# A change to a kernel

A Trainium2 kernel in raw Bass. Each change is traced through the code before it is run; then its result is given, and at the end why.

## The inputs

From the reference program:

~~~python
kernel_name = 'mk_adj_resnorm_d2_adj_128_91160b'
_drawn_inputs = setup_inputs
def setup_inputs(seed: int = 0):
    np.random.seed(seed)
    _w = jnp.asarray
    def _rec_inputs():
        import jax
        import jax.numpy as jnp
        _gk = jax.random.key(seed)
        x = -0.000929 + 1 * jax.random.normal(jax.random.fold_in(_gk, 1), (8192, 128), jnp.float32)
        _a = jax.random.bernoulli(jax.random.fold_in(_gk, 2), 0.000976562, (8192, 8192))
        adj = _a.astype(jnp.int32)
        return x, adj
    x, adj = _rec_inputs()
    def _L0_gnn_setup():
        import jax, jax.numpy as jnp
        import numpy as np
        from jax import lax
        N = 8192
        D = 128
        CHUNK = 128
        key = jax.random.key(seed)
        k1, k2 = jax.random.split(key)
        x = jax.random.normal(k1, (N, D), dtype=jnp.float32)
        adj = jax.random.randint(k2, (N, N), 0, 2, dtype=jnp.int32)
        return {'x': x, 'adj': adj}
    _L0_gnn_all = _L0_gnn_setup()
    _L0_gnn_in = {k: v for k, v in _L0_gnn_all.items() if k in ()}
    del _L0_gnn_all
    def _L1_gnn_setup():
        import jax, jax.numpy as jnp
        import numpy as np
        N = 8192
        D_IN = 128
        D_HID = 256
        D_OUT = 128
        key = jax.random.key(seed)
        k_x, k_a, k0, k1, k2, k3 = jax.random.split(key, 6)
        x = jax.random.normal(k_x, (N, D_IN), dtype=jnp.float32)
        adj_matrix = jax.random.randint(k_a, (N, N), 0, 2, dtype=jnp.int32)
        s0 = 1.0 / np.sqrt(D_IN)
        s1 = 1.0 / np.sqrt(D_HID)
        w_self_0 = jax.random.uniform(k0, (D_HID, D_IN), jnp.float32, -s0, s0)
        w_neigh_0 = jax.random.uniform(k1, (D_HID, D_IN), jnp.float32, -s0, s0)
        w_self_1 = jax.random.uniform(k2, (D_OUT, D_HID), jnp.float32, -s1, s1)
        w_neigh_1 = jax.random.uniform(k3, (D_OUT, D_HID), jnp.float32, -s1, s1)
        return {'x': x, 'adj_matrix': adj_matrix, 'w_self_0': w_self_0, 'w_neigh_0': w_neigh_0, 'w_self_1': w_self_1, 'w_neigh_1': w_neigh_1}
    _L1_gnn_all = _L1_gnn_setup()
    _L1_gnn_in = {k: v for k, v in _L1_gnn_all.items() if k in ('w_self_0', 'w_neigh_0', 'w_self_1', 'w_neigh_1', )}
    del _L1_gnn_all
    return {
        "x": x,
        "adj": adj,
        "L1_gnn_w_self_0": _L1_gnn_in["w_self_0"],
        "L1_gnn_w_neigh_0": _L1_gnn_in["w_neigh_0"],
        "L1_gnn_w_self_1": _L1_gnn_in["w_self_1"],
        "L1_gnn_w_neigh_1": _L1_gnn_in["w_neigh_1"],
    }
def setup_inputs(seed=0):
    import zlib
    import numpy as np
    out = dict(_drawn_inputs(seed))
    spreads = {}
    factors = {}
    for name, (base, spread) in spreads.items():
        noise = np.random.default_rng([zlib.crc32(name.encode()), seed]).standard_normal(out[name].shape)
        drawn = base * np.exp(spread * noise) if base else spread * noise
        out[name] = jnp.asarray(drawn.astype(out[name].dtype))
    for name, factor in factors.items():
        out[name] = (out[name] * factor).astype(out[name].dtype)
    return out
~~~

## The kernel

This version passes the check below. Parts that the changes do not touch are left out, as marked.

~~~python
import concourse.bass as bass
from concourse import mybir
from contextlib import ExitStack
def graph_max_then_sum_layers(nc, x, adj, w_self_0, w_neigh_0, w_self_1, w_neigh_1, out):
    fp32 = mybir.dt.float32
    bf16 = mybir.dt.bfloat16
    fp16 = mybir.dt.float16
    fp8 = mybir.dt.float8e4
    i32 = mybir.dt.int32
    u32 = mybir.dt.uint32
    u16 = mybir.dt.uint16
    ALU = mybir.AluOpType
    ACT = mybir.ActivationFunctionType
    AX = mybir.AxisListType
    N, D = x.shape
# ... lines 16 to 18 left out
    NT = N // P
    ST = 8
    NG = NT // ST
    GR = ST * P
    WB = 16
    NW = N // WB
    WT = P // WB
    GB = NG // 4
    GS = GB * GR
    NWS = (N - GS) // WB
# ... lines 29 to 41 left out
    X_SCALE = 4096.0
# ... lines 43 to 52 left out
    class Chain:
        def __init__(self, eng, sem):
            self.eng, self.sem, self.n = eng, sem, 0
# ... lines 56 to 59 left out
        def wait(self, n=None):
            if self.n:
                self.eng.wait_ge(self.sem, self.n if n is None else n)
        def restart(self):
            if self.n:
                self.wait()
                self.eng.sem_clear(self.sem)
            self.n = 0
    def after(eng, sem, value, first):
        if not isinstance(value, int) or value > 0:
            eng.wait_ge(sem, value)
    with ExitStack() as whole:
# ... lines 72 to 80 left out
        adj_t_bits = sb("adj_t_bits", [P, NT, NWS], u16)
        feat_hi = sb("feat_hi", [P, NT, D], fp16)
        feat_lo = sb("feat_lo", [P, NT, D], fp16)
# ... lines 84 to 87 left out
        BANKS = 8
        OB = 2
        NP = NT // 2
        BPB = WB // BANKS
        CH = 4
        CR = CH * P
        NC = NT // CH
        neigh_t = adj_rows[0][:, :].bitcast(fp32)
        open_bits = [adj_rows[1][:, :].bitcast(u16)[:, i * 2 * WB * HWD:(i + 1) * 2 * WB * HWD].rearrange("p (o b w) -> p o b w", o=2, b=WB) for i in range(OB)]
        bank = [pb(f"bank{i}", [P, 512], fp32) for i in range(BANKS)]
# ... lines 98 to 104 left out
        zero_row = sb("zero_row", [1, D], fp32)
        flag = sb("flag", [P, 1], fp32)
        flag_all = sb("flag_all", [P, 1], fp32)
        flag_word = sb("flag_word", [P, 1], i32)
        waits = {e: sem(f"waits_{n}") for n, e in enumerate((nc.tensor.engine, nc.scalar.engine, nc.gpsimd.engine, nc.vector.engine, nc.sync.engine))}
        def stand_apart(eng):
            eng.sem_inc(waits[eng.engine], 1)
# ... lines 112 to 186 stand in the diff
        sum_stored = [sem(f"sum_stored{i}") for i in range(MB)]
        def gather_sums(pool, rnd, g, table):
            def store_sum(s):
                pool.wait_ge(sums_reduced, rnd * ST + s + 1)
                pool.indirect_dma_start(sum_dram, bass.IndirectOffsetOnAxis(ap=sum_lists[:, s, C_ROW:C_ROW + 1], axis=0),
                                        near_max[s % MB][:, :], None, bounds_check=GS - 1, oob_is_err=False).then_inc(sum_stored[s % MB], 16)
            pool.dma_start(sum_lists[:, :, :], group_rows(list_dram, g)).then_inc(sum_lists_in, 16)
# ... lines 194 to 210 left out
        def place_slots(dve, v, rnd):
            dve.wait_ge(sum_lists_in, (rnd + 1) * 16)
            v(nc.vector.tensor_tensor(spare_slots[:, :, :], slot_number[:, :].unsqueeze(1).to_broadcast([P, ST, TOP]),
                                      sum_lists[:, :, C_DEG:C_DEG + 1].to_broadcast([P, ST, TOP]), ALU.is_ge))
            v.wait()
            v(nc.vector.scalar_tensor_tensor(sum_at[:, :, :], spare_slots[:, :, :], float(N), sum_lists[:, :, 0:TOP], ALU.mult, ALU.max))
            v.wait()
            dve.sem_inc(sum_at_ready, 1)
        def reduce_sum(dve, v, rnd, s):
            dve.wait_ge(sum_landed[s], (rnd + 1) * CAPS[s] * 16)
            if rnd * (ST // MB) + s // MB:
                dve.wait_ge(sum_stored[s % MB], (rnd * (ST // MB) + s // MB) * 16)
            v(nc.vector.tensor_reduce(near_max[s % MB][:, :], gathered[:, G_AT[s]:G_AT[s] + CAPS[s], :].rearrange("p k d -> p d k"), AX.X, ALU.add))
            v.wait()
            dve.sem_inc(sums_reduced, 1)
# ... lines 226 to 239 left out
        with ExitStack() as stage:
# ... lines 241 to 275 left out
            x_nat = [f[:, NT - ST:NT, :].bitcast(fp32).rearrange("p s (h d) -> p (s h d)", h=1).rearrange("p (s d) -> p s d", d=D)
                     for f in (feat_hi, feat_lo)]
# ... lines 278 to 286 left out
            pt = [bank[4 + i][:, 0:NT * WT] for i in range(2)]
# ... lines 288 to 318 left out
            def _(sync):
                def group(u):
                    for t in range(ST):
                        after(sync, words_t_ready, u * ST + t - 1, u)
                        after(sync, deg_ready, u * ST + t - 1, u)
                        sync.dma_start(adj_rows[t % 2][:, :], adj[bass.ds((u * ST + t) * P, P), :]).then_inc(adj_landed[t % 2], 16)
                group(0)
                if NG > 1:
                    with sync.Fori(1, NG) as u:
                        group(u)
            @block.tensor
            def _(pe):
# ... lines 331 to 335 left out
                def group(u, sorted_group):
                    for t in range(ST):
                        if t == KEYS_AT and sorted_group is not None:
                            keys(sorted_group)
                        by_byte = adj_rows[t % 2][:, :].bitcast(fp8)
                        by_word = by_byte.rearrange("p (c k b) -> p c k b", k=WB, b=4)
                        by_block = by_byte.rearrange("p (j q b) -> p j q b", q=P, b=4)
                        pe.wait_ge(adj_landed[t % 2], (u * (ST // 2) + t // 2 + 1) * 16)
                        after(pe, words_read, u * ST + t - WORD_BANKS + 1, u)
                        stand_apart(pe)
                        for k in range(WB):
                            last = nc.tensor.matmul(pw[t % WORD_BANKS], row_pack[:, k, :], by_word[:, :, k, 0], start=(k == 0), stop=(k == WB - 1))
                        last.then_inc(words_ready, 1)
                        after(pe, words_t_read, u * ST + t - 1, u)
                        stand_apart(pe)
                        for j in range(NT):
                            last = nc.tensor.matmul(pt[t % 2][:, j * WT:(j + 1) * WT], by_block[:, j, :, 0], col_pack[:, :], start=True, stop=True)
                        last.then_inc(words_t_ready, 1)
                group(0, None)
                if NG > 1:
                    with pe.Fori(1, NG) as u:
                        group(u, u - 1)
# ... lines 358 to 367 stand in the diff
            def _(act):
                a = Chain(act, act_own)
                act.wait_ge(const_a, 1)
                def root(norm):
                    act.wait_ge(var_ready, norm + 1)
                    nc.scalar.activation(std[:, :], moments[:, :, 1], ACT.Sqrt, bias=eps[:, :]).then_inc(std_ready, 1)
                def group(u, norm):
                    for t in range(ST):
                        act.wait_ge(adj_landed[t % 2], (u * (ST // 2) + t // 2 + 1) * 16)
                        if t == 0:
                            after(act, deg_read, u, u)
                        stand_apart(act)
                        for c in range(DEG_PARTS):
                            if a.n >= 2:
                                a.wait(a.n - 1)
                            a(nc.scalar.activation(deg_junk[c % 2][:, :], adj_rows[t % 2][:, c * DP:(c + 1) * DP], ACT.Square,
                                                   bias=deg_bias[:, :], accum_out=deg_parts[:, t, c:c + 1], saturate=False))
                        a.wait()
                        act.sem_inc(deg_ready, 1)
                        act.wait_ge(words_t_ready, u * ST + t + 1)
                        at = (u * ST + t) * WT - (0 if isinstance(u, int) and u < GB else NW - NWS)
                        nc.scalar.activation(adj_t_bits[:, :, bass.ds(at, WT)],
                                             pt[t % 2].rearrange("p (j w) -> p j w", w=WT), ACT.Copy).then_inc(words_t_read, 1)
                        if t == NORM_AT and norm is not None:
                            root(norm)
                    a.restart()
                for u in range(min(3, NG)):
                    group(u, None)
                if NG > 3:
                    with act.Fori(3, NG) as u:
# ... lines 398 to 405 stand in the diff
                pool.wait_ge(pool_own, 1)
                pool.affine_select(out=ident[:, :], in_=ident[:, :], compare_op=ALU.not_equal, fill=1.0, base=0,
                                   pattern=[[-1, P]], channel_multiplier=1).then_inc(pool_own, 1)
                pool.memset(ones[:, :], 1.0).then_inc(pool_own, 1)
                for k in range(WB):
                    pool.memset(pow2[:, k:k + 1], 2.0 ** (k + FP8_ONE)).then_inc(pool_own, 1)
                for s in range(ST):
# ... lines 413 to 446 left out
                def load_lists(u, par):
                    pool.wait_ge(records_stored, (u + 1) * ST * 16)
                    stand_apart(pool)
                    if not isinstance(u, int) or u > 1:
# ... lines 451 to 469 left out
                def group(u, par, before, stored, following):
                    for s in range(ST):
                        if s == LATE and following:
                            store_lists(u + 1)
                        gather(u, s, par)
                        if s < 2:
                            if before is not None:
                                store_max(before, ST - 2 + s, 1 - par)
                        else:
# ... lines 479 to 485 stand in the diff
                    if following:
                        copy_degrees(u + 1, 1 - par)
                for t in (x1_dram, g_dram):
                    pool.dma_start(t[N:N + 1, :], zero_row[:, :]).then_inc(zero_stored, 16)
                store_lists(0)
                load_lists(0, 0)
                copy_degrees(0, 0)
                group(0, 0, None, None, True)
                if NG > 2:
                    group(1, 1, 0, None, True)
                    if NG > 4:
                        with pool.Fori(1, NG // 2 - 1) as pair:
                            for par in range(2):
                                u = pair * 2 + par
                                group(u, par, u - 1, u - 2, True)
                    group(NG - 2, 0, NG - 3, NG - 4, True)
                group(NG - 1, 1, NG - 2, NG - 3 if NG > 2 else None, False)
                for s in range(ST - 2, ST):
                    store_max(NG - 1, s, 1)
                store_x1(NG - 2)
                load_natural(NG - 1)
                store_x1(NG - 1)
                pool.wait_ge(x1_stored, NG * 16)
                pool.wait_ge(zero_stored, 32)
                if GB:
                    gather_sums(pool, 0, 0, x1_dram)
            @block.vector
            def _(dve):
# ... lines 514 to 516 left out
                v(TT(row_pack[:, :, :], ident[:, :].unsqueeze(1).to_broadcast([P, WB, P]),
                     pow2[:, :].unsqueeze(2).to_broadcast([P, WB, P]), ALU.mult))
                v(TT(col_terms[:, :, :], ident[:, :].rearrange("p (m k) -> p m k", k=WB),
                     pow2[:, :].unsqueeze(1).to_broadcast([P, WT, WB]), ALU.mult))
# ... lines 521 to 524 left out
                v(nc.vector.tensor_reduce(col_sum[:, :], col_terms[:, :, :], AX.X, ALU.add))
# ... lines 526 to 545 left out
                def neighbours(u):
                    dve.wait_ge(deg_ready, (u + 1) * ST)
                    v(nc.vector.tensor_reduce(deg[:, :], deg_parts[:, :, :], AX.X, ALU.add))
# ... lines 549 to 552 left out
                    v(TS(base[:, :, :], word_at[:, :, :], float(WB), float(1 - 127), ALU.mult, ALU.add))
# ... lines 554 to 561 left out
                    v(TT(cand[:, :, :, :], cand[:, :, :, :].bitcast(u32), base[:, :, :].unsqueeze(2).to_broadcast([P, ST, LEVELS, TOP]), ALU.add))
                    v.wait()
                    v(STT(cand[:, :, :, :], bit[:, :, :, :], 0.0, cand[:, :, :, :], ALU.is_gt, ALU.mult))
# ... lines 565 to 575 left out
                    v(TS(deg[:, :], deg[:, :], -DEG_BASE, 8.0, ALU.add, ALU.mult))
                    v.wait()
                    v(nc.vector.tensor_reduce(listed[:, :], near_on[:, :, :], AX.X, ALU.add))
                    v.wait()
                    v(TT(over[:, :], deg[:, :], listed[:, :], ALU.not_equal))
                    v(TS(key[:, :], deg[:, :], 64.0, float(GR), ALU.min, ALU.mult))
                    v.wait()
                    v(nc.vector.tensor_reduce(over1[:, :], over[:, :], AX.X, ALU.max))
                    v(TT(key[:, :], key[:, :], local_rowf[:, :], ALU.add))
                    v.wait()
                    v(TT(flag[:, :], flag[:, :], over1[:, :], ALU.max))
                def sort_rows(u):
                    for half in range(2):
# ... lines 589 to 591 left out
                        v(TT(key_diag[:, :, :], ident[:, :].unsqueeze(1).to_broadcast([P, n, P]),
                             key[:, half * n:half * n + n].unsqueeze(2).to_broadcast([P, n, P]), ALU.mult))
                        v.wait()
                        dve.sem_inc(diag_ready, 1)
                    v(TS(near_on[:, :, :], near_on[:, :, :], -1.0, 1.0, ALU.mult, ALU.add))
                    v.wait()
                    v(TT(near_on[:, :, :], near_on[:, :, :], near[:, :, 0:1].to_broadcast([P, ST, TOP]), ALU.mult))
                    v.wait()
                    v(TT(near[:, :, :], near[:, :, :], near_on[:, :, :], ALU.add))
# ... lines 601 to 604 left out
                    v(TS(record[:, :, 0:TOP], near[:, :, :], -1.0, None, ALU.add))
# ... lines 606 to 609 left out
                    for t in range(ST):
                        for half in range(2):
                            v(TS(rank_junk[:, half * GR // 2:(half + 1) * GR // 2], pk[half], key[:, t:t + 1],
                                 0.0 if half == 0 else rank[:, t:t + 1], ALU.is_gt, ALU.add, accum_out=rank[:, t:t + 1]))
# ... lines 614 to 616 left out
                    v(TT(rank[:, :], rank[:, :], global_row[:, :], ALU.add))
# ... lines 618 to 620 left out
                    v(TS(global_row[:, :], global_row[:, :], float(GR), None, ALU.add))
                    dve.sem_inc(records_ready, 1)
                def reduce_max(u, s):
# ... lines 624 to 634 left out
                    v(TS(near_max[s % MB][:, :], near_max[s % MB][:, :], has_near[:, s:s + 1], None, ALU.mult))
                    v.wait()
                    dve.sem_inc(max_ready, 1)
                def take_moments(u):
                    dve.wait_ge(nat_landed, (u + 1) * 48)
                    for half in range(2):
                        part = m_nat[:, half * ST // 2:(half + 1) * ST // 2, :]
                        v(TT(part, part, x_nat[half], ALU.add))
# ... lines 643 to 650 left out
                def scale_rows(u):
# ... lines 652 to 654 left out
                    for s in range(ST):
                        v(TS(m_nat[:, s, :], m_nat[:, s, :], moments[:, s, 0:1], rstd[:, s:s + 1], ALU.subtract, ALU.mult))
                    v.wait()
                    dve.sem_inc(x1_ready, 1)
                    hi = feat_hi[:, bass.ds(u * ST, ST), :]
                    v(TS(hi, m_nat[:, :, :], X_SCALE, None, ALU.mult))
                    v.wait()
                    v(STT(feat_lo[:, bass.ds(u * ST, ST), :], m_nat[:, :, :], X_SCALE, hi, ALU.mult, ALU.subtract))
                    v.wait()
                    dve.sem_inc(feat_ready["a"], 1)
                def normalise(u):
                    take_moments(u)
                    scale_rows(u)
                def group(u, late, reduced, normed):
                    turns = {1: ((late, 3),), 2: ((late, 4),), 5: ((late, 5),), 6: ((late, 6),), 7: ((late, 7),)}
                    def reduce_if(g, s):
                        if g is not None:
                            reduce_max(g, s)
                    for t in range(ST):
                        extract(u, t)
                        if t == NORM_AT - 2 and normed is not None:
                            take_moments(normed)
                        if t == NORM_AT - 1 and normed is not None:
                            scale_rows(normed)
                        for turn in turns.get(t, ()):
                            reduce_if(*turn)
                    neighbours(u)
                    reduce_if(reduced, 0)
                    sort_rows(u)
                    reduce_if(reduced, 1)
                    reduce_if(reduced, 2)
                    v.restart()
                v.restart()
                group(0, None, None, None)
                group(1, None, 0, None)
                if NG > 2:
                    group(2, 0, 1, None)
# ... lines 692 to 730 stand in the diff
        with nc.Block() as block:
            @block.gpsimd
            def _(pool):
                pool.partition_all_reduce(flag_all[:, :], flag[:, :], P, bass.bass_isa.ReduceOp.max).then_inc(flag_reduced, 1)
            @block.vector
            def _(dve):
                dve.wait_ge(flag_reduced, 1)
# ... lines 738 to 741 left out
        def general(eng):
            return eng.value_load(flag_word[0:1, 0:1], min_val=0, max_val=1)
        with ExitStack() as stage:
            sb, pb, sem = allocator(stage)
            x_t = adj_t_bits[:, :, :].bitcast(fp32).rearrange("p a b -> p (a b)")
            if NT * NWS // 2 < N + N // 2:
# ... lines 748 to 775 left out
            with nc.Block() as block:
                @block.sync
                def _(sync):
                    with sync.If(general(sync) != 0):
                        with sync.Fori(0, NT) as t:
# ... lines 781 to 783 left out
                        with sync.Fori(0, N) as i:
# ... lines 785 to 787 left out
                        with sync.Fori(0, NT) as t:
                            sync.wait_ge(x1_ready, t)
                            stand_apart(sync)
                            sync.wait_ge(x_turned, NT)
# ... lines 792 to 800 left out
                def _(pe):
                    with pe.If(general(pe) != 0):
                        with pe.Fori(0, NT) as t:
# ... lines 804 to 806 left out
                        pe.wait_ge(x_kept, NT)
                        with pe.Fori(0, NT) as t:
# ... lines 809 to 813 left out
                def _(act):
                    with act.If(general(act) != 0):
                        with act.Fori(0, NT) as t:
                            act.wait_ge(x_turned, t + 1)
                            nc.scalar.activation(x_t[:, bass.ds(t * P, P)], turn, ACT.Copy).then_inc(x_kept, 1)
                        with act.Fori(0, NT) as t:
# ... lines 820 to 824 left out
                def _(dve):
                    with dve.If(general(dve) != 0):
# ... lines 827 to 829 left out
                        dve.wait_ge(x_kept, NT)
                        v.restart()
                        def take_row(i, part):
                            dve.wait_ge(row_in, i * 16 + 16)
                            v(TS(penalty, adj_row[:, :], 0.0, NEGATIVE, ALU.is_equal, ALU.mult))
# ... lines 835 to 837 left out
                            v(TT(penalty, penalty, x_t, ALU.add))
# ... lines 839 to 842 left out
                            v(TT(max_t[part][:, bass.ds(i - part * (N // 2), 1)], row_max[:, 0:1], row_max[:, 1:2], ALU.mult))
                            v.restart()
                            dve.sem_inc(row_done, 1)
                        def finish_tile(t, part):
                            v(nc.vector.tensor_copy(m_tile[:, :], max_t[part][:, bass.ds(t * P - part * (N // 2), P)]))
# ... lines 848 to 851 left out
                            v(TT(x_tile[:, :], turn, x_tile[:, :], ALU.add))
# ... lines 853 to 861 left out
                            v(TS(x_tile[:, :], x_tile[:, :], moments[:, 0:1], row_max[:, 0:1], ALU.subtract, ALU.mult))
                            v.wait()
                            hi = feat_hi[:, bass.ds(t, 1), :].rearrange("p o d -> p (o d)")
                            v(TS(hi, x_tile[:, :], X_SCALE, None, ALU.mult))
                            v.wait()
                            v(nc.vector.scalar_tensor_tensor(feat_lo[:, bass.ds(t, 1), :].rearrange("p o d -> p (o d)"),
                                                             x_tile[:, :], X_SCALE, hi, ALU.mult, ALU.subtract))
                            v.restart()
                            dve.sem_inc(x1_ready, 1)
                        for part in range(2):
                            with dve.Fori(part * (N // 2), (part + 1) * (N // 2)) as i:
                                take_row(i, part)
                        for part in range(2):
                            with dve.Fori(part * (NT // 2), (part + 1) * (NT // 2)) as t:
                                finish_tile(t, part)
                    with dve.Else():
                        dve.nop()
        with ExitStack() as stage:
# ... lines 880 to 902 left out
            def general_sums(name, evacuate):
# ... lines 904 to 910 left out
                def general_sync(sync):
                    with sync.Fori(0, NC) as c:
                        with sync.Fori(0, NT) as jb:
                            sync.wait_ge(multiplied, c * NT + jb)
                            stand_apart(sync)
                            sync.dma_start(gen_adj, adj[bass.ds(c * CR, CR), bass.ds(jb * P, P)].rearrange("(s p) j -> p s j", p=P)).then_inc(block_in, 16)
                def general_vector(dve):
                    v = Chain(dve, gen_own)
                    with dve.Fori(0, NC) as c:
                        with dve.Fori(0, NT) as jb:
                            dve.wait_ge(block_in, (c * NT + jb) * 16 + 16)
                            v(nc.vector.tensor_scalar(gen_adjf, gen_adj, 2.0, None, ALU.mult))
                            v(nc.vector.tensor_tensor(gen_feat, feat_hi[:, bass.ds(jb, 1), :].rearrange("p o d -> p (o d)"),
                                                      feat_lo[:, bass.ds(jb, 1), :].rearrange("p o d -> p (o d)"), ALU.add))
                            v.restart()
                            dve.sem_inc(converted, 1)
                        dve.wait_ge(multiplied, c * NT + NT)
                        v(evacuate(dve, neigh_t[:, bass.ds(c * CR, CR)], bank[1][:, 0:CR]))
                        v.restart()
                        dve.sem_inc(summed, 1)
                def general_scalar(act):
                    with act.Fori(0, NC * NT) as n:
                        act.wait_ge(block_turned, n + 1)
                        nc.scalar.activation(gen_adj_t, bank[0][:, 0:CR], ACT.Copy).then_inc(block_copied, 1)
                def general_tensor(pe):
                    with pe.Fori(0, NC) as c:
                        def block_of(jb, first, final):
                            pe.wait_ge(converted, c * NT + jb + 1)
# ... lines 939 to 941 left out
                            pe.wait_ge(block_copied, c * NT + jb + 1)
                            if first:
                                pe.wait_ge(summed, c)
                            nc.tensor.matmul(bank[1][:, 0:CR], gen_feat, gen_adj_t, start=first, stop=final).then_inc(multiplied, 1)
                        block_of(0, True, False)
                        with pe.Fori(1, NT - 1) as jb:
                            block_of(jb, False, False)
                        block_of(NT - 1, False, True)
                with nc.Block() as block:
                    @block.sync
                    def _(sync):
# ... lines 953 to 957 left out
                    def _(pe):
# ... lines 959 to 963 left out
                    def _(act):
# ... lines 965 to 969 left out
                    def _(dve):
# ... lines 971 to 974 left out
            general_sums("a", take_neighbour_sum)
# ... lines 976 to 997 left out
            g32 = [feat_hi[:, :, :].bitcast(fp32), feat_lo[:, :, :].bitcast(fp32)]
            with nc.Block() as block:
                @block.sync
                def _(sync):
                    for n, w in enumerate((w_self_0, w_neigh_0)):
                        sync.dma_start(w_raw[:, n * HK:(n + 1) * HK, :], w.rearrange("(k p) d -> p k d", p=P)).then_inc(w_landed, 16)
                    for n, w in enumerate((w_self_1, w_neigh_1)):
# ... lines 1005 to 1016 left out
                    with sync.Fori(1, (NC - GC) // 2) as pair:
# ... lines 1018 to 1027 left out
                def _(pe):
# ... lines 1029 to 1064 left out
                    with pe.Fori(1, (NC - GC) // 2) as pair:
# ... lines 1066 to 1068 left out
                    for p in range(NC - GC, NC):
                        if GB > 1 and chunk_at(p) == GR // CR:
# ... lines 1071 to 1074 left out
                def _(act):
# ... lines 1076 to 1089 left out
                    with act.Fori(1, NC // 2 - 1) as pair:
# ... lines 1091 to 1095 left out
                def _(pool):
                    if GB > 1:
# ... lines 1098 to 1101 left out
                def _(dve):
# ... lines 1103 to 1114 left out
                    def chunks(start, end):
                        if end - start > 2 and end <= NC - GC:
                            with dve.Fori(start, end) as p:
                                chunk(p, p + GC)
                        else:
                            for p in range(start, end):
                                chunk(p, chunk_at(p))
                    def keep_general(rows, sums):
                        v(nc.vector.tensor_scalar(relu_t[0][:, :], sums, keep[:, :], None, ALU.mult))
                        v.wait()
                        v(nc.vector.scalar_tensor_tensor(rows, rows, flag_all[:, :], relu_t[0][:, :], ALU.mult, ALU.add))
                    at = 0
                    if GB > 1:
                        v(nc.vector.tensor_scalar(keep[:, :], flag_all[:, :], -1.0, 1.0, ALU.mult, ALU.add))
                        place_slots(dve, v, 1)
                        for s, place in enumerate((3, 5, 6, 8, 9, 10, 11, 12)):
                            chunks(at, place)
                            at = place
                            reduce_sum(dve, v, 1, s)
                        second = NC - GC + GR // CR
                        chunks(at, second)
                        at = second
                        take_turned_sums(dve, v, 1, 1, keep_general)
                    chunks(at, NC)
# ... lines 1139 to 1147 left out
                    v(nc.vector.tensor_scalar(gm[:, 3:4], gm[:, 1:2], 2.0 ** -15, None, ALU.mult))
                    v(nc.vector.reciprocal(gm[:, 2:3], gm[:, 1:2]))
                    v.wait()
                    v(nc.vector.tensor_scalar(gm[:, 2:3], gm[:, 2:3], 2.0 ** 14, None, ALU.mult))
                    v.wait()
                    v.restart()
            def add_self_term(eng, rows, sums):
                return nc.vector.scalar_tensor_tensor(rows, sums, gm[:, 3:4], rows, ALU.mult, ALU.add)
            with nc.Block() as block:
                @block.gpsimd
                def _(pool):
                    with pool.If(general(pool) == 0):
                        for g in range(GB):
                            gather_sums(pool, GB + g, g, g_dram)
# ... lines 1162 to 1164 left out
                def _(dve):
                    v = Chain(dve, split_own)
                    def split(u):
                        of_group = bass.ds(u * ST, ST)
                        for hf in range(2):
                            v(nc.vector.tensor_scalar(g_scaled[:, :, hf * (D // 2):(hf + 1) * (D // 2)], g32[hf][:, of_group, :], gm[:, 2:3], None, ALU.mult))
                        v.wait()
                        v(nc.vector.tensor_copy(feat_hi[:, of_group, :], g_scaled[:, :, :]))
                        v.wait()
                        v(nc.vector.tensor_tensor(feat_lo[:, of_group, :], g_scaled[:, :, :], feat_hi[:, of_group, :], ALU.subtract))
                        v.restart()
                        dve.sem_inc(feat_ready["b"], 1)
                    with dve.If(general(dve) == 0):
                        def groups(start, end):
                            if start == 0 < end:
                                split(0)
                                open_blocks(dve, "b", 0, 0, ST)
                                start = 1
                            if end > start:
                                with dve.Fori(start, end) as u:
                                    split(u)
                                    for k in range(ST // 2):
                                        open_pair(dve, "b", 0, u * (ST // 2) + k, k % OB)
                        steps = [(0, place_slots, GB)] + [(n, reduce_sum, GB, s) for s, n in enumerate((2, 3, 4, 5, 5, 6, 6, 6))]
                        if GB > 1:
                            steps.append((7, place_slots, GB + 1))
                        at = 0
                        for place, step, *of in steps if GB else ():
                            groups(at, max(at, min(place, NG)))
                            at = max(at, min(place, NG))
                            step(dve, v, *of)
                            v.restart()
                        groups(at, NG)
                        take_sums(dve, "b", 0, add_self_term)
                        at = 0
                        for s, place in enumerate((4, 10, 16, 20, 24, 28, 32, 36)) if GB > 1 else ():
                            open_blocks(dve, "b", 1, at, place)
                            at = place
                            reduce_sum(dve, v, GB + 1, s)
                        open_blocks(dve, "b", 1, at, NT)
                        take_sums(dve, "b", 1, add_self_term)
                        dve.wait_ge(sums_read_v["b"], 2 * BANKS)
                        for g in range(GB):
                            take_turned_sums(dve, v, GB + g, g, lambda rows, sums: v(nc.vector.tensor_tensor(rows, rows, sums, ALU.add)))
                        v.restart()
                    with dve.Else():
                        with dve.Fori(0, NG) as u:
                            split(u)
                @block.tensor
# ... lines 1214 to 1220 stand in the diff
                    with pe.Else():
                        pe.nop()
            general_sums("b", add_self_term)
            res_landed = [sem(f"res_landed{i}") for i in range(2)]
            relu_ready = sem("relu_ready")
            turned = sem("turned")
# ... lines 1227 to 1236 left out
            with nc.Block() as block:
                @block.sync
                def _(sync):
# ... lines 1240 to 1245 left out
                    with sync.Fori(1, NC // 2) as pair:
# ... lines 1247 to 1250 left out
                def _(pool):
# ... lines 1252 to 1256 left out
                    with pool.Fori(0, NC // YB) as q:
# ... lines 1258 to 1261 left out
                def _(pe):
# ... lines 1263 to 1271 left out
                    with pe.Fori(1, NC // 2) as pair:
# ... lines 1273 to 1276 left out
                def _(act):
# ... lines 1278 to 1281 left out
                    def root(c, i):
                        act.wait_ge(var2_ready, c + 1)
                        nc.scalar.activation(std[i % 2][:, :], moments[i % 2][:, :, 1], ACT.Sqrt, bias=eps[:, :]).then_inc(std2_ready, 1)
# ... lines 1285 to 1290 left out
                    def chunks(q, first, final):
                        for i in range(YB):
                            c = q * YB + i
                            if not (final and i == YB - 1):
                                relu(c + 1, (i + 1) % 2, first and i == 0)
                            root(c, i)
                            if not (first and i == 0):
# ... lines 1298 to 1300 left out
                    if NQ > 2:
                        with act.Fori(1, NQ - 1) as q:
# ... lines 1303 to 1307 left out
                def _(dve):
# ... lines 1309 to 1311 left out
                    def take_moments(c, i, skip):
# ... lines 1313 to 1316 left out
                        v(nc.vector.tensor_tensor(y[i].rearrange("p s d -> p (s d)"), bank[i % 2][:, 0:CR],
                                                  x1c[i % 2][:, :, :].rearrange("p s d -> p (s d)"), ALU.add))
# ... lines 1319 to 1327 left out
                    def take_scales(c, i):
# ... lines 1329 to 1331 left out
                        v(nc.vector.scalar_tensor_tensor(shift[i % 2][:, :], moments[i % 2][:, :, 0], -1.0, rstd[i % 2][:, :], ALU.mult, ALU.mult))
                        v.wait()
                        dve.sem_inc(scales_ready, 1)
                    def chunks(q, first):
                        for i in range(YB):
                            take_moments(q * YB + i, i, first)
                            if not (first and i == 0):
# ... lines 1339 to 1341 left out
                    if NQ > 1:
                        with dve.Fori(1, NQ) as q:
# ... lines 1344 to 1363 left out
~~~

## The check

Each version is built for the chip and then run in the instruction-level simulator with its race detector on. The run must end, and the outputs must be finite and agree with the reference within bounds. A version can fail by a data race, a semaphore race, a deadlock, NaN or inf, wrong values, a read of memory that it has not written, or a refusal by the build. The simulator fills memory that was never written with NaN and refuses most reads of bytes that still belong to an earlier tile.

## Change 1, to the kernel above

~~~diff
--- before.py
+++ after.py
@@ -112,75 +112,85 @@
         opened, opened_used, sums_ready, sums_read_v, sums_read_a, feat_ready = (
             {layer: sem(f"{name}_{layer}") for layer in "ab"}
             for name in ("opened", "opened_used", "sums_ready", "sums_read_v", "sums_read_a", "feat_ready"))
-        def open_pair(dve, layer, half, q, buf):
-            if isinstance(q, int) and q < OB:
-                if half and q < OB - 1:
-                    dve.wait_ge(opened_used[layer], NP - OB + q + 1)
-                elif half:
-                    dve.wait_ge(sums_ready[layer], BANKS)
-            else:
-                dve.wait_ge(opened_used[layer], half * (NP - 1) + q - OB + 1)
+        PARTS = {"a": ((0, 0, NG - 1), (1, 0, NG), (0, NG - 1, NG)), "b": ((0, 0, NG), (1, 0, NG))}
+        GP = ST // 2
+        def pairs_before(layer, part):
+            return sum((g1 - g0) * GP for _, g0, g1 in PARTS[layer][:part])
+        def open_pair(dve, layer, part, q, buf):
+            half, g0, _ = PARTS[layer][part]
+            place, before = q - g0 * GP, pairs_before(layer, part)
+            if not isinstance(q, int) or place >= OB:
+                dve.wait_ge(opened_used[layer], before - part + place - OB + 1)
+            elif part and place == OB - 1:
+                dve.wait_ge(sums_ready[layer], part * BANKS)
+            elif part:
+                dve.wait_ge(opened_used[layer], before - part - (OB - place - 2))
             for b in range(WB):
                 shift = (14 - b, ALU.logical_shift_left) if b <= 14 else (1, ALU.logical_shift_right)
                 last = nc.vector.tensor_scalar(open_bits[buf][:, :, b, :], adj_t_bits[:, bass.ds(q * 2, 2), half * HWD:(half + 1) * HWD],
                                                shift[0], 0x4000, shift[1], ALU.bitwise_and)
             last.then_inc(opened[layer], 1)
-        def open_blocks(dve, layer, half, start, end):
-            q, end = start // 2, end // 2
+        def open_blocks(dve, layer, part, start, end):
+            q, end, first = start // 2, end // 2, PARTS[layer][part][1] * GP
             while q < end:
                 rounds = (end - q) // OB
-                if q >= OB and q % OB == 0 and rounds > 1:
+                if q - first >= OB and q % OB == 0 and rounds > 1:
                     with dve.Fori(q // OB, q // OB + rounds) as n:
                         for buf in range(OB):
-                            open_pair(dve, layer, half, n * OB + buf, buf)
+                            open_pair(dve, layer, part, n * OB + buf, buf)
                     q += rounds * OB
                 else:
-                    open_pair(dve, layer, half, q, q % OB)
+                    open_pair(dve, layer, part, q, q % OB)
                     q += 1
-        def multiply_half(pe, layer, half):
+        def multiply_part(pe, layer, part):
+            _, g0, g1 = PARTS[layer][part]
             def multiply(q, odd, buf, first, final):
                 if not odd:
-                    pe.wait_ge(opened[layer], half * NP + q + 1)
+                    pe.wait_ge(opened[layer], pairs_before(layer, part) + q - g0 * GP + 1)
                 jb = q * 2 + odd
-                for part, feat in enumerate((feat_hi, feat_lo)):
+                for n, feat in enumerate((feat_hi, feat_lo)):
                     for g in range(BANKS):
-                        if first and part == 0 and half:
+                        if first and n == 0 and part:
                             if layer == "a" and g % 2:
-                                pe.wait_ge(sums_read_a[layer], g // 2 + 1)
+                                pe.wait_ge(sums_read_a[layer], (part - 1) * (BANKS // 2) + g // 2 + 1)
+                            elif layer == "a":
+                                pe.wait_ge(sums_read_v[layer], (part - 1) * (BANKS // 2) + g // 2 + 1)
                             else:
-                                pe.wait_ge(sums_read_v[layer], (g // 2 if layer == "a" else g) + 1)
+                                pe.wait_ge(sums_read_v[layer], (part - 1) * BANKS + g + 1)
                         last = nc.tensor.matmul(
                             bank[g][:, 0:BPB * HWD], feat[:, bass.ds(jb, 1), :].rearrange("p o d -> p (o d)"),
                             open_bits[buf][:, odd, BPB * g:BPB * (g + 1), :].bitcast(fp16).rearrange("p b w -> p (b w)"),
-                            start=(first and part == 0), stop=(final and part == 1))
-                        if final and part == 1:
+                            start=(first and n == 0), stop=(final and n == 1))
+                        if final and n == 1:
                             last.then_inc(sums_ready[layer], 1)
                 if odd and not final:
                     last.then_inc(opened_used[layer], 1)
             def group(u, first, final):
-                if not half:
-                    pe.wait_ge(feat_ready[layer], u + 1)
+                pe.wait_ge(feat_ready[layer], u + 1)
                 for k in range(ST):
-                    multiply(u * (ST // 2) + k // 2, k % 2, k // 2 % OB, first and k == 0, final and k == ST - 1)
-            group(0, True, False)
-            if NG > 2:
-                with pe.Fori(1, NG - 1) as u:
+                    multiply(u * GP + k // 2, k % 2, k // 2 % OB, first and k == 0, final and k == ST - 1)
+            group(g0, True, g1 - g0 == 1)
+            if g1 - g0 > 2:
+                with pe.Fori(g0 + 1, g1 - 1) as u:
                     group(u, False, False)
-            group(NG - 1, False, True)
+            if g1 - g0 > 1:
+                group(g1 - 1, False, True)
         def rows_of(half, g):
             part = neigh_t[:, GS + half * HN:GS + (half + 1) * HN].rearrange("p (w b) -> p b w", b=WB)
             return part[:, BPB * g:BPB * (g + 1), :]
         def bank_rows(g):
             return bank[g][:, 0:BPB * HWD].rearrange("p (b w) -> p b w", b=BPB)
-        def take_sums(eng, layer, half, evacuate):
+        def take_sums(eng, layer, part, evacuate, shared=False):
             on_act = eng.engine == nc.scalar.engine
-            for g in range(int(on_act), BANKS, 2 if layer == "a" else 1):
-                eng.wait_ge(sums_ready[layer], half * BANKS + g + 1)
-                evacuate(eng, rows_of(half, g), bank_rows(g)).then_inc((sums_read_a if on_act else sums_read_v)[layer], 1)
+            for g in range(int(on_act), BANKS, 2 if shared else 1):
+                eng.wait_ge(sums_ready[layer], part * BANKS + g + 1)
+                evacuate(eng, rows_of(PARTS[layer][part][0], g), bank_rows(g)).then_inc((sums_read_a if on_act else sums_read_v)[layer], 1)
         def take_neighbour_sum(eng, rows, sums):
             if eng.engine == nc.scalar.engine:
                 return nc.scalar.activation(rows, sums, ACT.Copy, scale=0.5 / X_SCALE)
             return nc.vector.tensor_scalar(rows, sums, 0.5 / X_SCALE, None, ALU.mult)
+        def add_neighbour_sum(eng, rows, sums):
+            return nc.vector.scalar_tensor_tensor(rows, sums, 0.5 / X_SCALE, rows, ALU.mult, ALU.add)
         sum_lists_in, sum_at_ready, sums_reduced, sum_nat_in, sums_turned, sums_taken, zero_stored = (
             sem(name) for name in ("sum_lists_in", "sum_at_ready", "sums_reduced", "sum_nat_in", "sums_turned", "sums_taken", "zero_stored"))
         sum_landed = [sem(f"sum_landed{s}") for s in range(ST)]
@@ -358,10 +368,10 @@
                 keys(NG - 1)
                 pe.wait_ge(words_t_read, NT)
                 pe.wait_ge(records_ready, NG)
-                for half in range(2):
-                    multiply_half(pe, "a", half)
+                for part in range(3):
+                    multiply_part(pe, "a", part)
                 if GB:
-                    pe.wait_ge(sums_read_v["a"], BANKS)
+                    pe.wait_ge(sums_read_v["a"], 2 * BANKS)
                     pe.wait_ge(sums_read_a["a"], BANKS)
                     turn_sums(pe, 0)
             @block.scalar
@@ -398,8 +408,8 @@
                         group(u, u - 3)
                 for norm in range(max(0, NG - 3), NG):
                     root(norm)
-                for half in range(2):
-                    take_sums(act, "a", half, take_neighbour_sum)
+                for part in range(2):
+                    take_sums(act, "a", part, take_neighbour_sum, shared=True)
             @block.gpsimd
             def _(pool):
                 pool.memset(ident[:, :], 0.0).then_inc(pool_own, 1)
@@ -479,7 +489,7 @@
                             store_max(u, s - 2, par)
                         if s == 0 and stored is not None:
                             store_x1(stored)
-                        if s == 3 and before is not None:
+                        if s == 2 and before is not None:
                             load_natural(before)
                         if s == LATE and following:
                             load_lists(u + 1, 1 - par)
@@ -692,39 +702,36 @@
                 if NG > 3:
                     with dve.Fori(3, NG) as u:
                         group(u, u - 2, u - 1, u - 3)
+                LAST, BEFORE = NG - 1, NG - 2
                 dve.wait_ge(words_t_read, NT)
                 dve.wait_ge(words_t_ready, NT)
                 dve.wait_ge(deg_ready, NT)
                 LAST, BEFORE = NG - 1, NG - 2
-                last_steps = [(6, normalise, NG - 3), (8, reduce_max, BEFORE, 3), (10, reduce_max, BEFORE, 4), (12, reduce_max, BEFORE, 5),
-                              (14, reduce_max, BEFORE, 6), (16, reduce_max, BEFORE, 7),
-                              (26, reduce_max, LAST, 0), (30, reduce_max, LAST, 1), (34, reduce_max, LAST, 2), (38, reduce_max, LAST, 3),
-                              (40, normalise, BEFORE), (42, reduce_max, LAST, 4), (44, reduce_max, LAST, 5), (48, reduce_max, LAST, 6),
-                              (50, reduce_max, LAST, 7), (56, normalise, LAST)]
-                at = 0
-                for n, (place, what, *of) in enumerate(last_steps):
-                    if of[0] < 0:
-                        continue
-                    place = min([place] + [g[0] * ST for _, w, *g in last_steps[n:] if w is normalise])
-                    open_blocks(dve, "a", 0, at, max(at, place))
-                    at = max(at, place)
-                    what(*of)
-                open_blocks(dve, "a", 0, at, NT)
-                take_sums(dve, "a", 0, take_neighbour_sum)
-                at = 0
-                if GB:
-                    open_blocks(dve, "a", 1, 0, 2)
-                    at = 2
-                    place_slots(dve, v, 0)
-                    for s, place in enumerate((14, 18, 22, 26, 30, 34, 36, 40)):
-                        open_blocks(dve, "a", 1, at, max(at, min(place, NT)))
-                        at = max(at, min(place, NT))
-                        reduce_sum(dve, v, 0, s)
-                open_blocks(dve, "a", 1, at, NT)
-                take_sums(dve, "a", 1, take_neighbour_sum)
+                def open_between(part, steps, behind):
+                    at, end = 0, PARTS["a"][part][2] * ST
+                    for n, (place, what, *of) in enumerate(steps):
+                        if what is normalise and of[0] < 0 or what is reduce_max and of[0] < 0:
+                            continue
+                        place = min([place, behind] + [g[0] * ST for _, w, *g in steps[n:] if w is normalise])
+                        open_blocks(dve, "a", part, at, max(at, min(place, end)))
+                        at = max(at, min(place, end))
+                        what(*of)
+                    open_blocks(dve, "a", part, at, end)
+                open_between(0, (
+                    (4, normalise, NG - 3), (8, reduce_max, BEFORE, 3), (10, reduce_max, BEFORE, 4), (16, reduce_max, BEFORE, 5),
+                    (20, reduce_max, BEFORE, 6), (22, reduce_max, BEFORE, 7), (32, reduce_max, LAST, 0), (38, reduce_max, LAST, 1),
+                    (44, reduce_max, LAST, 2), (46, normalise, BEFORE), (48, reduce_max, LAST, 3), (54, reduce_max, LAST, 4)), NT)
+                take_sums(dve, "a", 0, take_neighbour_sum, shared=True)
+                gathered_steps = ((22, place_slots, dve, v, 0),) + tuple(
+                    (place, reduce_sum, dve, v, 0, s) for s, place in enumerate((34, 40, 44, 48, 52, 54, 58, 60)))
+                open_between(1, (
+                    (2, reduce_max, LAST, 5), (4, reduce_max, LAST, 6), (8, reduce_max, LAST, 7), (12, normalise, LAST))
+                    + (gathered_steps if GB else ()), NT)
+                take_sums(dve, "a", 1, take_neighbour_sum, shared=True)
+                open_blocks(dve, "a", 2, LAST * ST, NT)
+                take_sums(dve, "a", 2, add_neighbour_sum)
                 if GB:
                     take_turned_sums(dve, v, 0, 0, lambda rows, sums: v(nc.vector.tensor_copy(rows, sums)))
-                dve.wait_ge(sums_read_v["a"], BANKS)
                 v.restart()
         flag_reduced = sem("flag_reduced")
         flag_own = sem("flag_own")
@@ -1214,7 +1221,7 @@
                 def _(pe):
                     with pe.If(general(pe) == 0):
                         for half in range(2):
-                            multiply_half(pe, "b", half)
+                            multiply_part(pe, "b", half)
                         pe.wait_ge(sums_read_v["b"], 2 * BANKS)
                         for g in range(GB):
                             turn_sums(pe, GB + g)
~~~

### Trace

1. Hunks in order.
 - `PARTS`: layer a becomes three passes, (half 0, groups 0..6), (half 1, groups 0..7), (half 0, group 7). Layer b keeps two. `open_pair`/`open_blocks` get new counts on `opened_used`, `sums_ready` and `opened`, over the `open_bits` buffers.
 - `multiply_part`: PE waits on `opened`, `sums_read_a`, `sums_read_v`, and `feat_ready` in every part; banks 0..7.
 - `take_sums`: new `shared` flag; new `add_neighbour_sum`, which reads and writes `neigh_t`.
 - PE tail: three parts, then `sums_read_v["a"]` to 16. ACT tail: two shared `take_sums` after the `root` loop.
 - Pool: `load_natural(before)` moves from s==3 to s==2.
 - DVE tail: new schedule through `open_between`; the final `sums_read_v` wait is gone.
 - Layer b PE: rename only.

2. Sizes: N=8192, NT=64, ST=8, NG=8, GB=2, GS=2048, NWS=384, OB=2, BANKS=8, BPB=2, NP=32, GP=4. HWD is set in a left-out line. Pairs per layer-a part are 28, 32, 4. PE increments `opened_used` on `if odd and not final`, so 27, 31, 3 times.

3. Do the `open_pair` waits match those counts? Part 1 (before=28): place 0 waits 28-1-0=27, which frees pair 26 in buffer 0. Place 1 waits `sums_ready` 8, covering pair 27 in buffer 1. Place 2 waits 28-1+2-2+1=28, meaning pair 0 of part 1 is used. Part 2 (before=60): place 0 (q=28, buffer 0) waits 58=27+31; place 1 waits `sums_ready` 16; place 2 waits 59. In part 0, place p waits p-1. All are the right release points.

4. PE's `opened` wait is `pairs_before + q - g0*GP + 1`: part 0 gives 1..28, part 1 gives 29..60, and part 2 gives 60+28-28+1=61 up to 64. These match one increment per opened pair.

5. Layer b: place 0 of part 1 waits 31 and the old form gave NP-OB+1=31. Place p≥2 gives 30+p, as 31+q-1 did. The bank reads wait g+1. Unchanged.

6. Bank reuse in layer a. Shared `take_sums` gives DVE banks 0,2,4,6 and ACT banks 1,3,5,7, four increments each per part. Part 1 on PE waits `sums_read_a` ≥ g//2+1 for odd banks; part 2 waits 4+g//2+1. DVE alone takes part 2 with 8 increments, so the v total is 4+4+8=16 and the a total is 8, meeting PE's tail waits.

7. `add_neighbour_sum` reads odd rows that ACT wrote in part 0. Is that ordered? PE waits `sums_read_a` before its part-1 odd banks, and DVE waits `sums_ready` ≥ 16+g+1, signalled by PE later. The order passes through PE. PE waits on DVE's own even rows in the same way. The operands are one PSUM input and one SBUF input, which VectorE allows (the Trainium skill, PSUM page: at most one tensor input from PSUM).

8. The `feat_hi[:, NT-ST:NT]` region also holds `x_nat`. Does PE read it before normalise(7)? Part 0 stops at jb=55, and group 7 in part 1 waits `feat_ready` 8. Closed.

9. Pool's move: at s==2 of group u, `store_max(before, 6)` and `(before, 7)` were issued at s=0,1, and `store_x1(stored)` at s=0. For u=7, `store_max(7,0)` precedes it, while DVE reduces (7,0), (7,1), (7,2) before normalise(6). The inner waits of `load_natural` are left out. From the printed order no new dependency on a later DVE step appears.

10. DVE part 0: normalise(5) at place 4; normalise(6) at min(46,64,48)=46. Pairs 0..22 open before normalise(6). Pair 22 waits `opened_used` 21, reaching pair 20 in group 5, which needs `feat_ready` 6. That was given at place 4. Part 0 then ends at block 56, with PE group 6 needing `feat_ready` 7, also given. So PE finishes part 0 and `sums_ready` reaches 8. DVE's `take_sums` for banks 0,2,4,6 completes, giving `sums_read_v`=4.

11. Who takes banks 1,3,5,7 at this moment? ACT's tail is `for norm in range(max(0, NG - 3), NG): root(norm)`, that is root(5), root(6), root(7), and only afterwards `take_sums(act, "a", part, ...)`. `root(norm)` begins with `act.wait_ge(var_ready, norm + 1)`, so root(7) waits for 8.

12. When does `var_ready` reach 8? Its increment sits in left-out lines of the moments/scale functions. The passing code runs them once per group, with a wait of norm+1 each and a `std_ready` in return. The main DVE loop calls them for 0..4 (`group(u, u-2, u-1, u-3)`, u=3..7), and the tail calls `normalise` for 5, 6, 7. The eighth therefore belongs to `normalise(LAST)`. Previously that was in the half-0 list, ahead of any half-1 work. Now it is in part 1: `(12, normalise, LAST)`, place min(12,64,56)=12.

13. Run part 1 on DVE. Place 2: `open_blocks(1,0,2)` opens pair 0 (`opened_used` 27 has been met), then reduce_max(7,5). Place 4: opens pair 1 (`sums_ready` 8 is met), then reduce_max(7,6). Place 8: opens pairs 2 and 3; q=2, q-first=2≥OB and rounds=(4-2)//2=1, so the plain branch runs `open_pair` with q=2, waiting `opened_used["a"]` ≥ 28. The value is 27.

14. Does PE supply the 28th? It comes from pair 0 of part 1, after jb=1. PE at jb=0, n=0: bank 0 waits `sums_read_v` ≥ 1, met. Bank 1 runs `pe.wait_ge(sums_read_a[layer], (part - 1) * (BANKS // 2) + g // 2 + 1)` = 1. ACT has taken nothing, so the value is 0 and PE stops.

15. The cycle: ACT at root(7) waits for DVE's normalise(7). DVE waits at pair 2 of part 1, ahead of place 12, for `opened_used` 28. PE waits for `sums_read_a` 1. That comes from ACT after root(7). Can ACT get past by another increment? No printed path raises `var_ready` before normalise(7), and an engine runs its waits in program order.

16. Could buffering save it? OB=2 allows only pairs 0 and 1 ahead, while place 12 requires pairs 0..5 to be opened. It does not.

17. Remaining place: the removed `dve.wait_ge(sums_read_v["a"], BANKS)`. With GB=2, PE's turn waits for 16, and the turned sums follow it. That place looks ordered, though the inner lines are left out.

18. Weighing: the pair counts, bank handovers and accumulation order hold. The three-engine wait cycle at the start of part 1 depends on no timing and is met on every schedule, before any output exists. The forecast is that the kernel will stall there.

Verdict before the run: it deadlocks (chance of passing: 3 in 100).

### Result

The version deadlocked.

~~~text
DeadlockException: Deadlock detected!
simulate(): machine quiescent with 61 timeline(s) still parked — deadlock:
  core 0 I-2092: parked on SemWait { wait: SyncWait { sync_type: semaphore, id: 113, ant_name: Some("sums_read_a_a"), wait_mode: sem_ge_imm, wait_value: Some(1), wait_reg: None }, receive_overhead_ns: 29 }
  core 0 I-2115: parked on De
~~~

## Trying a fix

Steps 11 to 15 found this: the parked wait for value 1 on sums_read_a_a is PE's bank 1 wait of part 1. The rest of the message is cut. ACT must take part 0's odd banks after root(6) and before root(7), which needs normalise(LAST).

~~~diff
--- before.py
+++ after.py
@@ -407,8 +407,9 @@
                     with act.Fori(3, NG) as u:
                         group(u, u - 3)
-                for norm in range(max(0, NG - 3), NG):
+                for norm in range(max(0, NG - 3), NG - 1):
                     root(norm)
-                for part in range(2):
-                    take_sums(act, "a", part, take_neighbour_sum, shared=True)
+                take_sums(act, "a", 0, take_neighbour_sum, shared=True)
+                root(NG - 1)
+                take_sums(act, "a", 1, take_neighbour_sum, shared=True)
             @block.gpsimd
             def _(pool):
~~~

root(5) and root(6) still serve part 0. PE then raises sums_ready to 8, ACT takes banks 1, 3, 5, 7, and PE can release pair 0 of part 1, so DVE reaches normalise(LAST) at place 12 and root(7) follows. ACT still totals 8 increments of sums_read_a. The remaining risk is a hidden race from the load_natural move or the dropped sums_read_v wait; the printed order suggests neither. Chance of passing: 87 in 100.

The patched version passed the check.

The run confirms the order root(5), root(6), part 0's odd banks, root(7), part 1's odd banks; the patched version was not run on a chip. The patch cures the fault and keeps all three passes. It gives up no order that the change could have used: with `normalise, LAST` in part 1 behind pair 2, root(7) can never precede ACT's part 0 bank reads. That root(7) needs `normalise(LAST)` rests on left-out lines, and the pass agrees with it. No run tested the `load_natural` move or the dropped `sums_read_v` wait alone.

## Why change 1 failed

The rule comes from the code: an engine meets its waits in program order, so a wait that another engine can satisfy only later must stand behind everything that this other engine needs first. Before the change, `normalise, LAST` stood in the half-0 list, ahead of any bank evacuation, so all roots could finish first. The debugging page of the Trainium skill lists unsatisfiable semaphore waits as a cause of hangs, so a chip would hang too (not run).

The trace in hindsight. The forecast of the deadlock was right, and steps 11 to 15 decided it. Step 12 took the `var_ready` increment from left-out lines. The repair supports it: the patched version differs from the failing one only in the place of root(7) on ACT, and it passes. Step 9's doubt about `load_natural` and step 17's about the removed `sums_read_v` wait are settled for the checker, since the patched version keeps both edits, though neither was tested alone.

To carry over. When a step that needs another engine's reply moves past a bank handover, list that engine's waits in program order and check that it frees the banks before it waits for the moved step. Count how far double buffering lets the producer run ahead.
